# A change to a kernel

A Trainium2 kernel in raw Bass. Each change is traced through the code before it is run; then its result is given, and at the end why.

## The inputs

From the reference program:

~~~python
kernel_name = 'mk_xattn_ffn_d4_seqx_r8_3784f4'
~~~

The reference program's inputs, by name, type and shape:

~~~text
x: float32 [8, 256, 128]
ctx_1024: float32 [8, 512, 128]
fside_BxS2_0: float32 [8, 512]
mask_Bx1xSxS2_ik0: int32 [8, 1, 256, 512]
mask_BxS2_bf1: bool [8, 512]
L0_ffn_router_w: float32 [16, 128]
L0_ffn_router_b: float32 [16]
L0_ffn_w1: float32 [512, 128]
L0_ffn_b1: float32 [512]
L0_ffn_w2: float32 [128, 512]
L0_ffn_b2: float32 [128]
L1_xattn_Wv: float32 [128, 128]
L1_xattn_Wk: float32 [128, 128]
L1_xattn_Wq: float32 [128, 128]
L1_xattn_Wo: float32 [128, 128]
L1_xattn_bo: float32 [128]
L1_ffn_norm1_w: float32 [128]
L1_ffn_w1: float32 [512, 128]
L1_ffn_act_scale: float32 [1]
L1_ffn_act_bias: float32 [1]
L1_ffn_norm2_w: float32 [512]
L1_ffn_w2: float32 [128, 512]
L2_xattn_Wq: float32 [1024, 128]
L2_xattn_Wkv: float32 [2048, 128]
L2_xattn_Wout: float32 [128, 1024]
L2_xattn_b_out: float32 [128]
L2_ffn_wqkv: float32 [2, 128, 1536]
L2_ffn_q_scale: float32 [2, 64]
L2_ffn_k_scale: float32 [2, 64]
L2_ffn_wo: float32 [2, 512, 128]
L2_ffn_ln_g: float32 [2, 128]
L2_ffn_ln_b: float32 [2, 128]
L2_ffn_w1: float32 [2, 128, 682]
L2_ffn_b1: float32 [2, 682]
L2_ffn_w2: float32 [2, 341, 128]
L2_ffn_b2: float32 [2, 128]
L3_xattn_wq: float32 [128, 128]
L3_xattn_bq: float32 [128]
L3_xattn_wk: float32 [128, 128]
L3_xattn_bk: float32 [128]
L3_xattn_wv: float32 [128, 128]
L3_xattn_bv: float32 [128]
L3_xattn_wo: float32 [128, 128]
L3_xattn_bo: float32 [128]
L3_ffn_clip_x: float32 [1]
L3_ffn_clip_down: float32 [1]
L3_ffn_w_gate: float32 [352, 128]
L3_ffn_w_up: float32 [352, 128]
L3_ffn_w_down: float32 [128, 352]
~~~

## The kernel

This version passes the check below. Parts that the changes do not touch are left out, as marked.

~~~python
import numpy as np
import concourse.bass as bass
from concourse import mybir
from contextlib import ExitStack
F32 = mybir.dt.float32
BF16 = mybir.dt.bfloat16
I32 = mybir.dt.int32
U8 = mybir.dt.uint8
ACT = mybir.ActivationFunctionType
ALU = mybir.AluOpType
AX = mybir.AxisListType
P = 128
B = 8
D = 128
S = 256
KV = 512
# ... lines 17 to 26 left out
        self.sem = ctx.enter_context(nc.semaphore(name))
        self.before = 0
# ... lines 29 to 59 left out
class Machine:
    def __init__(self, nc, ctx, dram):
# ... lines 62 to 104 left out
        self.max_spread = sig("max_spread")
# ... lines 106 to 160 left out
        self.step = sig("step")
# ... lines 162 to 165 left out
        self.consts = {}
def sbuf(m, ctx, name, shape, dt=F32):
    return ctx.enter_context(m.nc.sbuf_tensor(name, shape, dt))
def psum(m, ctx, name, shape, dt=F32):
    return ctx.enter_context(m.nc.psum_tensor(name, shape, dt))
CONSTS = [("minus_half", 64), ("ident", P), ("spread4", 4 * P), ("spread2", 8 * P),
          ("ones", P), ("band", 3 * P), ("shift", P), ("last", P),
# ... lines 173 to 175 left out
def load_constants(m, ctx):
    nc, d = m.nc, m.dram
    widths = dict(CONSTS)
    c = sbuf(m, ctx, "consts", [P, sum(widths.values())])
    m.consts_bf = sbuf(m, ctx, "consts_bf", [P, sum(widths[n] for n in CONSTS_BF)], BF16)
    at = at_bf = 0
    for name, w in CONSTS:
        m.consts[name] = c[:, at:at + w]
        if name == CONSTS_BF[0]:
            m.consts_source = c[:, at:at + m.consts_bf.shape[1]]
        if name in CONSTS_BF:
            m.consts[name + "_bf"] = m.consts_bf[:, at_bf:at_bf + w]
            at_bf += w
        at += w
    with nc.Block() as block:
        @block.sync
        def _(sp):
            sp.dma_start(m.x, d["x"].rearrange("(t p) d -> p t d", p=P)).then_inc(m.loaded.sem, 16)
            sp.dma_start(c[:, 0:FIRST_CONSTS], d["consts"][:, 0:FIRST_CONSTS]).then_inc(m.loaded.sem, 16)
            sp.dma_start(c[:, FIRST_CONSTS:], d["consts"][:, FIRST_CONSTS:]).then_inc(m.tables_loaded.sem, 16)
# ... lines 196 to 212 left out
class Norm:
    def __init__(self, m, ctx, tiles, tag, buffers=2, dummies=0):
# ... lines 215 to 243 left out
    def pool(self, pool, b):
        m, half = self.m, self.tiles // 2
        for w in range(2):
            pool.wait_ge(*m.var_eps.after(2 * b + w + 1))
            pool.tensor_tensor(self.rs[:, w * half:w * half + half], self.ve[:, w * half:w * half + half],
                               m.consts["minus_half"][:, 0:half], ALU.pow).then_inc(m.row_rstd.sem, 1)
# ... lines 250 to 253 left out
def l0_cross_attention(m):
    nc, d, x, k = m.nc, m.dram, m.x, m.consts
    with ExitStack() as ctx:
        sb = lambda name, shape, dt=F32: sbuf(m, ctx, f"{name}_l0x", shape, dt)
# ... lines 258 to 266 left out
        ring = Ring([psum(m, ctx, f"ring{n}_l0x", [P, 512]) for n in range(2)], m.filled, m.drained, 0, lead=TURNS)
        first = lambda f: (0, 0, f - ring.lead)
        s_ps = [psum(m, ctx, f"s_ps{j}_l0x", [P, KV]) for j in range(TPB)]
        t_ps = [psum(m, ctx, f"t_ps{j}_l0x", [P, KV]) for j in range(TPB)]
        y_ps = [psum(m, ctx, f"y_ps{u}_l0x", [P, TPB * D]) for u in range(2)]
        with nc.Block() as block:
# ... lines 273 to 287 left out
            def _(dve):
# ... lines 289 to 294 left out
                with dve.Fori(0, PAIRS) as i:
                    for u in range(2):
                        b = 2 * i + u
                        for j in range(TPB):
                            dve.wait_ge(*m.turned.after(TPB * b + j + 1))
                            dve.tensor_copy(pT[j][:].rearrange("p c t -> p (c t)"), t_ps[j][:]).then_inc(m.turned_copied.sem, 1)
# ... lines 301 to 305 left out
                        for j in range(TPB):
                            ins = dve.scalar_tensor_tensor(out=x[:, TPB * b + j, :], in0=y_ps[u][:, j * D:(j + 1) * D],
# ... lines 308 to 332 left out
            def _(pe):
# ... lines 334 to 343 left out
                with pe.Fori(0, PAIRS) as i:
                    for u in range(2):
                        b = 2 * i + u
                        pe.wait_ge(*m.streamed[1 - u].after(32 * (i + u + 1)))
                        for j in range(TPB):
                            pe.wait_ge(*m.probs_ready.after(TPB * b + j + 1))
                            pe.wait_ge(*m.turned_copied.after(TPB * b + j - 1))
                            for c in range(CPB):
                                ins = pe.transpose(t_ps[j][:, c * P:(c + 1) * P], probs[j][:, c * P:(c + 1) * P], k["ident"])
                            ins.then_inc(m.turned.sem, 1)
                            scores(i + u, 1 - u, j)
                        pe.wait_ge(*m.pv_copied.after(b - 1))
                        for j in range(TPB):
                            pe.wait_ge(*m.turned_copied.after(TPB * b + j + 1))
                            for c in range(CPB):
                                ins = pe.matmul(y_ps[u][:, j * D:(j + 1) * D], pT[j][:, c, :], rows[:, bass.ds(CPB * b + c, 1), :],
                                                start=(c == 0), stop=(c == CPB - 1))
                        ins.then_inc(m.pv_done.sem, 1)
        norm.close(1)
        ring.close()
        for s, n in ((m.streamed[0], 32 * (PAIRS + 1)), (m.streamed[1], 32 * PAIRS), (m.zeroed, 1), (m.h_moved, B + 2),
# ... lines 365 to 370 stand in the diff
        if pe is not None:
            pe.wait_ge(*m.normed.after(4 * f + 4))
            pe.wait_ge(*ring.free(*at))
            for j in range(4):
                ins = pe.transpose(ring.bank(*at[1:])[:, j * P:(j + 1) * P], src[:, 4 * f + j, :], m.consts["ident"])
            ins.then_inc(ring.fills(*at[1:]), 1)
        if act is not None:
            act.wait_ge(*ring.full(*at))
            act.activation(dst[:, f * 512:(f + 1) * 512], ring.bank(*at[1:])[:], ACT.Copy).then_inc(ring.drains(*at[1:]), 1)
def l0_block_ffn(m):
    nc, d, x, k = m.nc, m.dram, m.x, m.consts
    pairs = m.first_pairs = FirstPairs(m)
    m.first_bits = FirstBits(m, pairs)
    keys = m.first_keys = FirstKeys(m, "l1x", biased=False)
    keys.takes(d["L1_xattn_Wk"])
    NB, TOP, HC = 16, 4, 4
    LOW, CHOSEN = -3.0e38, 3.0e38
    T, BT = B * S, 512
    STEPS, TS = T // BT, BT // P
    with ExitStack() as ctx:
        sb = lambda name, shape, dt=F32: sbuf(m, ctx, f"{name}_l0f", shape, dt)
# ... lines 392 to 406 left out
        ring = Ring([psum(m, ctx, f"ring{n}_l0f", [P, BT]) for n in range(4)], m.filled, m.drained, HC // 2, lead=TURNS + 1)
        first = lambda f: (0, 0, f - ring.lead)
        yT_ps = [psum(m, ctx, f"yT_ps{u}_l0f", [P, BT]) for u in range(2)]
        y_ps = [psum(m, ctx, f"y_ps{u}_l0f", [P, BT]) for u in range(2)]
        assert STEPS == PAIRS
        with nc.Block() as block:
# ... lines 413 to 430 left out
            def _(dve):
# ... lines 432 to 459 left out
                with dve.Fori(0, STEPS // 2) as i:
                    for u in range(2):
                        dve.wait_ge(*m.turned.after(2 * i + u + 1))
                        tiles = x[:, bass.ds(TS * (2 * i + u), TS), :]
                        dve.tensor_tensor(tiles, y_ps[u][:].rearrange("p (t d) -> p t d", d=D), tiles, ALU.add)\
# ... lines 465 to 467 left out
            def _(act):
                turn_all(m, None, act, ring, first, None, xnT)
                keys.scalar(act, [t[:] for t in y_ps])
# ... lines 471 to 486 left out
            def _(pe):
                turn_all(m, pe, None, ring, first, norm.xn[0], None)
                keys.tensor(pe, [t[:] for t in y_ps])
# ... lines 490 to 504 left out
                for w in range(2):
# ... lines 506 to 508 left out
                    for j in range(NT // 2):
                        ins = pe.transpose(bank[0:NB, j * P:(j + 1) * P], chosen[:, w * NT // 2 + j, :], k["ident_bf"])
# ... lines 511 to 513 left out
                with pe.Fori(0, STEPS) as i:
                    for c in range(HC):
                        pe.wait_ge(*ring.free(i, 0, SPREAD + c))
                        pe.matmul(ring.bank(0, SPREAD + c)[:], k["spread4_bf"][:, c * P:(c + 1) * P], chosenT[:, bass.ds(i * BT, BT)],
                                  start=True, stop=True).then_inc(ring.fills(0, SPREAD + c), 1)
                with pe.Fori(0, STEPS // 2) as i:
# ... lines 520 to 526 left out
                    for u in range(2):
# ... lines 528 to 530 left out
                        for t in range(TS):
                            ins = pe.transpose(y_ps[u][:, t * D:(t + 1) * D], yT[u][:, t * P:(t + 1) * P], k["ident"])
# ... lines 533 to 547 left out
class FirstKeys:
    STACK = [(0, 0, 0), (8, 0, 1), (16, 1, 0), (24, 1, 1), (32, 0, 2), (40, 2, 0)]
    def __init__(self, m, tag, biased):
        self.held = ExitStack()
        sb = lambda name, shape, dt=F32: sbuf(m, self.held, f"{name}_{tag}_first", shape, dt)
# ... lines 553 to 561 left out
        self.ones = sb("ones", [3, KV], BF16)
# ... lines 563 to 581 left out
    def move(self, sp):
# ... lines 583 to 586 left out
        for b in range(2):
            if b == 0:
                sp.wait_ge(*self.ones_set)
                for kT in self.kT:
                    for r in (self.ones_row, 64 + self.ones_row):
                        sp.dma_start(kT[r:r + 3, :, :], self.ones[:].unsqueeze(1).to_broadcast([3, HEADS // 2, KV]))\
# ... lines 593 to 620 left out
    def gpsimd(self, pool):
        m = self.m
        pool.memset(self.zero[:], 0.0).then_inc(m.first_keys_zeroed.sem, 1)
        pool.memset(self.ones[:], 1.0).then_inc(m.first_keys_ones.sem, 1)
# ... lines 625 to 641 left out
def pair_attention(m, tag, wq, wk, wv, wo, bo, bq=None, bk=None, bv=None, mask=None, mask_t=None, key_bias=None, follow=None):
    nc, d, x, k = m.nc, m.dram, m.x, m.consts
# ... lines 644 to 672 left out
    with ExitStack() as ctx:
        sb = lambda name, shape, dt=F32: sbuf(m, ctx, f"{name}_{tag}", shape, dt)
# ... lines 675 to 709 left out
        st_ps = [psum(m, ctx, f"st_ps{n}_{tag}", [P, 2, 512]) for n in range(2)]
        s_ps = [psum(m, ctx, f"s_ps{n}_{tag}", [P, KV]) for n in range(2)]
        pv_ps = psum(m, ctx, f"pv_ps_{tag}", [P, 512])
        misc = psum(m, ctx, f"misc_{tag}", [P, 512])
# ... lines 714 to 729 left out
        with nc.Block() as block:
            @block.sync
            def _(sp):
# ... lines 733 to 760 left out
                def set_ones(n):
                    for w in range(2):
                        if n == 2:
                            sp.dma_start(kT[n][64 * w + R1:64 * w + R2, :, :], first.ones[:].unsqueeze(1).to_broadcast([3, PP, KV]))\
                                .then_inc(m.stack_landed[n].sem, 16)
                        if biased:
                            sp.dma_start(q[n][64 * w + 48:64 * w + 51, :, :], first.ones[:, 0:S].unsqueeze(1).to_broadcast([3, PP, S]))\
# ... lines 768 to 899 left out
            def _(dve):
# ... lines 901 to 950 left out
                if bv is not None:
                    dve.wait_ge(*m.loaded.after(NLOAD))
                    dve.tensor_scalar(bv_all[:], k["ones"], bv_s[:, 0:1], None, ALU.mult).then_inc(m.ready_made.sem, 1)
# ... lines 954 to 1043 left out
            def _(pe):
                def fill(job, b, half):
# ... lines 1046 to 1065 left out
                    if job == MX:
                        pe.wait_ge(*m.max_split.after(2 * b + half + 1))
                        for j in range(TPB):
                            ins = pe.matmul(misc[0:24, j * P:(j + 1) * P], mparts[:, j].rearrange("p w r n -> p (w r n)"), k["ident_bf"],
# ... lines 1070 to 1082 left out
                def mask_scores(t, j):
# ... lines 1084 to 1088 left out
                    for w in range(2):
                        pe.matmul(st_ps[j][:, w, :], k["ident_bf"], maskT_b[b % 2][:, 2 * j:2 * j + 2, :].rearrange("p c t -> p (c t)"),
# ... lines 1091 to 1134 left out
                if bv is None:
                    pe.matmul(misc[:, 0:D], k["ones"][0:1, :], bo_s[:], start=True, stop=True).then_inc(m.bo_turned.sem, 1)
                else:
                    pe.wait_ge(*m.ready_made.after(2))
                    pe.matmul(misc[:, 0:D], k["ones"][0:1, :], bo_s[:], start=True, stop=False)
# ... lines 1140 to 1173 left out
class FirstPairs:
    def __init__(self, m):
        self.held = ExitStack()
        sb = lambda name, shape, dt=F32: sbuf(m, self.held, f"{name}_l2x_first", shape, dt)
# ... lines 1178 to 1180 left out
    def extend(self):
        sb = lambda name, shape, dt=F32: sbuf(self.m, self.held, f"{name}_l2x_first", shape, dt)
# ... lines 1183 to 1204 left out
class FirstBits:
    EPS_NORM, EPS_Q, QMAX = 1e-8, 1e-5, 127.0
# ... lines 1207 to 1226 left out
    def power(self, pool, b):
        m, cols = self.m, slice(TPB * b, TPB * (b + 1))
        pool.wait_ge(*m.out_eps.after(b + 1))
        pool.tensor_tensor(self.rs[:, cols], self.ve[:, cols], m.consts["minus_half"][:, 0:TPB], ALU.pow).then_inc(m.out_rstd.sem, 1)
    def square_power(self, pool, b):
        m, cols = self.m, slice(TPB * b, TPB * (b + 1))
        pool.wait_ge(*m.bits_squares.after(b + 1))
        pool.tensor_tensor(self.rr[:, cols], self.ms[:, cols], m.consts["minus_half"][:, 0:TPB], ALU.pow).then_inc(m.bits_powers.sem, 1)
# ... lines 1235 to 1271 left out
    def scales(self, dve, b):
# ... lines 1273 to 1278 left out
        dve.tensor_scalar(am, am, self.EPS_Q, None, ALU.max).then_inc(m.bits_step.sem, 1)
# ... lines 1280 to 1295 left out
class FirstLocal:
    SHIFT, TURN, QK, V = 0, 1, 2, 2 + 2 * TPB
    JOBS = V + TPB
    def __init__(self, m, pairs):
        NH, HD = 8, 64
        self.held = ExitStack()
        sb = lambda name, shape, dt=F32: sbuf(m, self.held, f"{name}_l2a_first", shape, dt)
# ... lines 1303 to 1315 left out
    def load(self, sp, layer):
        m, d = self.m, self.m.dram
        sp.dma_start(self.wqkv[:], d["L2_ffn_wqkv"][layer]).then_inc(m.local_loaded.sem, 16)
        for w, name in enumerate(("L2_ffn_q_scale", "L2_ffn_k_scale")):
            sp.dma_start(self.scales[:, w, :], d[name][layer].partition_broadcast(P)).then_inc(m.local_loaded.sem, 16)
    def fill(self, pe, n, out, empty):
        m, k = self.m, self.m.consts
# ... lines 1323 to 1350 left out
    def power(self, pool, j):
        m, cols = self.m, slice(j * 2 * self.NH, (j + 1) * 2 * self.NH)
        pool.wait_ge(*m.local_squares_ready.after(j + 1))
        pool.tensor_tensor(self.rn[:, cols], self.ssc[:, cols], m.consts["minus_half"][:, 0:2 * self.NH], ALU.pow).then_inc(m.local_powers.sem, 1)
    def tables(self, dve):
        m, k, HD = self.m, self.m.consts, self.HD
# ... lines 1357 to 1398 left out
def wide_attention(m):
    nc, d, x, k = m.nc, m.dram, m.x, m.consts
# ... lines 1401 to 1423 left out
    before = [(XT, 0, 0), (Q, 0, 0)]
# ... lines 1425 to 1429 left out
    with ExitStack() as ctx:
        sb = lambda name, shape, dt=F32: sbuf(m, ctx, f"{name}_l2x", shape, dt)
# ... lines 1432 to 1449 left out
        inv_rest, nothing = sb("inv_rest", [P, TPB * HEADS]), sb("nothing", [P, TPB * HEADS])
# ... lines 1451 to 1456 left out
        ring = [psum(m, ctx, f"ring{n}_l2x", [P, 512]) for n in range(RING)]
        s_ps = [psum(m, ctx, f"s_ps{n}_l2x", [P, KV]) for n in range(2)]
        t_ps = [psum(m, ctx, f"t_ps{n}_l2x", [P, KV]) for n in range(2)]
        bank = lambda job: ring[number[job] % RING]
# ... lines 1461 to 1473 left out
        with nc.Block() as block:
# ... lines 1475 to 1523 left out
            def _(dve):
# ... lines 1525 to 1605 left out
                for b in range(B):
                    for s in range(STEPS):
# ... lines 1608 to 1611 left out
                        for c in (2 * s, 2 * s + 1):
# ... lines 1613 to 1616 left out
                            dve.tensor_copy(pT[g % 2][:, hh, :, j * P:(j + 1) * P], t_ps[c % 2][:].rearrange("p (c t) -> p c t", t=P))\
# ... lines 1618 to 1680 left out
            def _(pe):
                def fill(job):
# ... lines 1683 to 1728 left out
                    if f == SUMS:
                        for j in range(TPB):
                            ins = pe.matmul(out[0:3 * HEADS, j * P:(j + 1) * P], inv_parts[:, j].rearrange("p r h -> p (r h)"), k["ident_bf"],
# ... lines 1732 to 1740 left out
                                                stop=(g == NG - 1))
                    ins.then_inc(fills(job), 1)
                def scores(b, s):
                    if s == 0 and b > 0:
                        for of in queries(b):
                            pe.wait_ge(*empty(of))
                    if (b, s) > (0, 0):
                        pe.wait_ge(*m.max_ready.after(UNITS * b + 2 * s))
                    if (b, s) == (0, 1):
                        for of in between:
                            pe.wait_ge(*empty(of))
                    for n in (2 * s, 2 * s + 1):
                        g, j, hh = unit(n)
                        rows = slice(hd * hh, hd * (hh + 1))
                        pe.matmul(s_ps[n % 2][:], q[b % 2][rows, g, j * P:(j + 1) * P], kT[b % 2][rows, g, :], start=True, stop=True)\
                            .then_inc(m.scores_ready.sem, 1)
                def turn_probs(b, s):
                    pe.wait_ge(*m.probs_ready.after(UNITS * b + 2 * s + 2))
                    for n in (2 * s, 2 * s + 1):
                        if (b, s) > (0, 0):
                            pe.wait_ge(*m.unit_copied[n % 2].after(STEPS * b + s))
# ... lines 1762 to 1767 stand in the diff
                scores(0, 0)
                for job in between:
                    fill(job)
                for b in range(B):
                    for s in range(STEPS):
                        if ahead(b, s)[0] < B:
                            scores(*ahead(b, s))
                        turn_probs(b, s)
                        for job in steps[b, s]:
                            fill(job)
                for job in behind:
                    fill(job)
        for n in range(RING):
            for s in (m.filled[n], m.drained[n]):
                s.before += len(range(n, len(jobs), RING))
        for s, n in ((m.loaded, 16), (m.step, 1), (m.ready_made, 1), (m.mask_landed[0], 16), (m.bias_loaded, 16),
                     (m.row_stats, NT), (m.row_moments, NT), (m.var_eps, 2), (m.row_rstd, 2), (m.normed, NT),
                     (m.streamed[0], 16 * (B // 2 - 1)), (m.streamed[1], 16 * (B // 2)), (m.mask_ready, B),
                     (m.bias_added, B), (m.scores_ready, UNITS * B), (m.max_ready, UNITS * B), (m.probs_ready, UNITS * B), (m.turned, UNITS * B),
                     (m.unit_copied[0], STEPS * B), (m.unit_copied[1], STEPS * B),
# ... lines 1788 to 1795 left out
class FirstQuant:
    I, QMAX = 352, 127.0
    ROWS = [min(P, 352 - c * P) for c in range(-(-352 // P))]
    NC, LAST = len(ROWS), ROWS[-1]
    def __init__(self, m):
        local, NC, I = m.local, self.NC, self.I
# ... lines 1802 to 1809 left out
        def cut(*shape):
            size = int(np.prod(shape))
            piece = m.first_pairs.wq[:, at[0]:at[0] + size]
            at[0] += size
            return piece if len(shape) == 1 else piece.rearrange("p (a b) -> p a b", b=shape[-1])
# ... lines 1815 to 1827 left out
        m, x, step = self.m, self.m.x, self.m.quant_step
# ... lines 1829 to 1850 left out
    def weights(self, dve, part):
# ... lines 1852 to 1854 left out
        step = m.quant_step
# ... lines 1856 to 1890 left out
        if part == 7 + 2 * NC:
            dve.tensor_scalar(self.diag, m.consts["ident"], dscale, None, ALU.mult).then_inc(m.quant_ready.sem, 1)
    def power(self, pool, b):
        m, cols = self.m, slice(TPB * b, TPB * (b + 1))
        pool.wait_ge(*m.out_eps.after(b + 1))
        pool.tensor_tensor(self.rs[:, cols], self.ve[:, cols], m.consts["minus_half"][:, 0:TPB], ALU.pow).then_inc(m.out_rstd.sem, 1)
# ... lines 1897 to 1908 left out
def l1_bit_ffn(m):
    nc, d, x, k = m.nc, m.dram, m.x, m.consts
    H = 512
    HC = H // P
    STEPS = 4
    TS = NT // STEPS
    EPS_NORM, EPS_Q, QMAX = FirstBits.EPS_NORM, FirstBits.EPS_Q, FirstBits.QMAX
    pairs, bits = m.first_pairs, m.first_bits
    pairs.extend()
    with ExitStack() as ctx:
        sb = lambda name, shape, dt=F32: sbuf(m, ctx, f"{name}_l1f", shape, dt)
        w, am_x = bits.w, bits.am
        wq = sb("wq", [P, 2, H], BF16)
        n2w = sb("n2w", [P, H])
        gain, offset = sb("gain", [P, 1]), sb("offset", [P, 1])
        wsum, wmean, wscale = sb("wsum", [P, 2]), sb("wmean", [P, 2]), sb("wscale", [P, 2])
        cc_x, ss, ms, rr, am, iv, qs, cc = [sb(name, [P, NT]) for name in ("cc_x", "ss", "ms", "rr", "am", "iv", "qs", "cc")]
        junk = sb("junk", [P, TS, H])
        xqT = sb("xqT", [P, NT * P], BF16)
        h, hr, hq = sb("h", [P, NT, H]), sb("hr", [P, NT, H]), sb("hq", [P, NT, H], BF16)
        hqT = sb("hqT", [P, NT, H], BF16)
# ... lines 1930 to 1936 stand in the diff
        for i in range(STEPS):
            jobs += [("hidden", TS * i + j) for j in range(TS)]
            lo = (VALUES if i < 2 else KEYS)[0] + TS * (i % 2)
            jobs += [("pairs", n) for n in range(lo, lo + TS)]
        number = {job: n for n, job in enumerate(jobs)}
        with nc.Block() as block:
            @block.sync
            def _(sp):
                for dst, src in ((n2w[:], d["L1_ffn_norm2_w"][0, :].partition_broadcast(P)),
                                 (gain[:], d["L1_ffn_act_scale"][0, :].partition_broadcast(P)),
                                 (offset[:], d["L1_ffn_act_bias"][0, :].partition_broadcast(P))):
                    sp.dma_start(dst, src).then_inc(m.loaded.sem, 16)
                pairs.sync(sp)
                sp.wait_ge(*m.first_pairs_loaded.after(48))
                pairs.sync_queries(sp)
                sp.wait_ge(*m.loaded.after(48))
            @block.gpsimd
            def _(pool):
                bits.power(pool, B - 1)
                bits.square_power(pool, B - 1)
                for i in range(STEPS):
# ... lines 1958 to 1961 left out
            def _(dve):
                def quantise_hidden(i):
# ... lines 1964 to 1969 left out
                    dve.tensor_tensor(r, r, n2w[:].unsqueeze(1).to_broadcast([P, TS, H]), ALU.mult).then_inc(m.step.sem, 1)
                    dve.wait_ge(*m.squares_summed.after(TS * (i + 1)))
                    dve.tensor_scalar(small(ms), small(ss), 1.0 / H, EPS_NORM, ALU.mult, ALU.add).then_inc(m.squares_ready.sem, 1)
# ... lines 1973 to 1978 left out
                    dve.tensor_scalar(small(am), small(am), EPS_Q, None, ALU.max).then_inc(m.step.sem, 1)
                    dve.wait_ge(*m.step.after(at + 5))
                    dve.reciprocal(small(iv), small(am)).then_inc(m.step.sem, 1)
                    dve.tensor_scalar(small(cc), small(am), 1.0 / QMAX, wmean[:, 1:2], ALU.mult, ALU.mult).then_inc(m.scales_ready.sem, 1)
                    dve.wait_ge(*m.step.after(at + 6))
                    dve.scalar_tensor_tensor(out=small(qs), in0=small(iv), scalar=QMAX, in1=small(rr), op0=ALU.mult, op1=ALU.mult).then_inc(m.step.sem, 1)
                    dve.wait_ge(*m.step.after(at + 7))
                    for j in range(TS * i, TS * (i + 1)):
                        dve.tensor_scalar(hr[:, j, :], hr[:, j, :], qs[:, j:j + 1], MAGIC, ALU.mult, ALU.add).then_inc(m.step.sem, 1)
                    dve.wait_ge(*m.step.after(at + 7 + TS))
                    dve.tensor_scalar(hq[:, rows, :], r, MAGIC, QMAX, ALU.subtract, ALU.min).then_inc(m.hidden_quantised.sem, 1)
                def add_output(i):
                    dve.wait_ge(*m.pv_done.after(i + 1))
                    dve.wait_ge(*m.scales_ready.after(2 + i + 1))
                    for j in range(TS):
                        t = TS * i + j
                        ins = dve.scalar_tensor_tensor(out=x[:, t, :], in0=y_ps[:, j * D:(j + 1) * D], scalar=cc[:, t:t + 1], in1=x[:, t, :],
                                                       op0=ALU.mult, op1=ALU.add)
                    ins.then_inc(m.x_updated.sem, 1)
                def scale_inputs(lo, hi):
                    dve.tensor_scalar(cc_x[:, lo:hi], am_x[:, lo:hi], 1.0 / QMAX, wmean[:, 0:1], ALU.mult, ALU.mult).then_inc(m.scales_ready.sem, 1)
                dve.tensor_reduce(wsum[:], w, AX.X, ALU.add, apply_absolute_value=True).then_inc(m.ready_made.sem, 1)
                bits.scales(dve, B - 2)
# ... lines 2002 to 2008 stand in the diff
                for n in range(2):
                    dve.tensor_scalar(w[:, n, :], w[:, n, :], wscale[:, n:n + 1], MAGIC, ALU.mult, ALU.add).then_inc(m.step.sem, 1)
                dve.wait_ge(*m.step.after(4))
                dve.tensor_scalar(w, w, MAGIC, 1.0, ALU.subtract, ALU.min).then_inc(m.step.sem, 1)
                dve.wait_ge(*m.step.after(5))
                dve.tensor_scalar(wq[:], w, -1.0, None, ALU.max).then_inc(m.ready_made.sem, 1)
                scale_inputs(0, 2 * TPB * 3)
                bits.round(dve, B - 2)
                for offset_of in (6, 7, 8, 10, 12):
                    bits.vector(dve, B - 1, offset_of)
                bits.scales(dve, B - 1)
                bits.round(dve, B - 1)
                scale_inputs(2 * TPB * 3, NT)
                dve.wait_ge(*m.loaded.after(48))
                quantise_hidden(0)
                for i in range(1, STEPS):
                    quantise_hidden(i)
                    add_output(i - 1)
                add_output(STEPS - 1)
                dve.wait_ge(*m.x_updated.after(STEPS))
            @block.scalar
            def _(act):
                def copy_inputs(f):
                    act.wait_ge(*m.x_turned.after(f + 1))
                    act.activation(xqT[:, f * 512:(f + 1) * 512], t_ps[f % 2][:, 0:256].bitcast(BF16), ACT.Copy).then_inc(m.turned_copied.sem, 1)
# ... lines 2034 to 2060 left out
                def copy_hidden(i):
                    for u in range(2):
                        act.wait_ge(*m.turned.after(2 * i + u + 1))
                        act.activation(hqT[:, TS * i + 2 * u:TS * i + 2 * u + 2, :].rearrange("p t n -> p (t n)"), t_ps[u][:].bitcast(BF16), ACT.Copy)\
# ... lines 2065 to 2082 left out
            def _(pe):
                def turn_inputs(f):
# ... lines 2085 to 2087 left out
                    for j in range(TS):
                        ins = pe.transpose(t_ps[f % 2][:].bitcast(BF16)[:, j * P:(j + 1) * P], bits.xq[:, TS * f + j, :], k["ident_bf"])
# ... lines 2090 to 2105 left out
                        pairs.product(pe, jobs[n][1], ring[n % TS][:]).then_inc(m.filled[n % TS].sem, 1)
                def turn_hidden(i):
                    pe.wait_ge(*m.hidden_quantised.after(i + 1))
                    for u in range(2):
                        pe.wait_ge(*m.turned_copied.after(2 * i + u + 3))
                        for j in range(2):
                            for c in range(HC):
                                ins = pe.transpose(t_ps[u][:].bitcast(BF16)[:, (j * HC + c) * P:(j * HC + c + 1) * P],
                                                   hq[:, TS * i + 2 * u + j, c * P:(c + 1) * P], k["ident_bf"])
                        ins.then_inc(m.turned.sem, 1)
                def output(i):
                    if i:
                        pe.wait_ge(*m.x_updated.after(i))
                    for u in range(2):
                        pe.wait_ge(*m.turned_copied.after(4 + 2 * i + u + 1))
                        for j in range(2):
                            t = 2 * u + j
                            for c in range(HC):
                                ins = pe.matmul(y_ps[:, t * D:(t + 1) * D], hqT[:, TS * i + t, c * P:(c + 1) * P],
                                                wq[:, 1, c * D:(c + 1) * D], start=(c == 0), stop=(c == HC - 1))
                    ins.then_inc(m.pv_done.sem, 1)
# ... lines 2127 to 2150 stand in the diff
        bits.close()
        for s, n in ((m.loaded, 48), (m.ready_made, 2), (m.max_spread, 1), (m.step, SETUP + ROW_STEPS * STEPS),
                     (m.squares_ready, STEPS), (m.powers_ready, STEPS), (m.scales_ready, 2 + STEPS),
                     (m.squares_summed, NT), (m.h_squared, STEPS), (m.hidden_quantised, STEPS), (m.x_turned, 4), (m.turned, 2 * STEPS),
                     (m.turned_copied, 4 + 2 * STEPS), (m.pv_done, STEPS), (m.x_updated, STEPS)):
            s.before += n
        for s in m.filled[0:TS] + m.drained[0:TS]:
            s.before += len(jobs) // TS
def shift_tokens(m, pe, dve, act, ring, first, hb):
    x, k = m.x, m.consts
    half, tiles = D // 2, NT // 2
    if dve is not None:
        dve.tensor_copy(hb[:, :, 0:half], x[:, :, 0:half]).then_inc(m.unshifted.sem, 1)
    for w in range(2):
        at = first(w)
        bank = ring.bank(*at[1:])[:].rearrange("p (t e) -> p t e", e=half)
        if pe is not None:
            pe.wait_ge(*ring.free(*at))
            pe.matmul(bank, k["shift"], x[:, tiles * w:tiles * (w + 1), half:D], start=True, stop=False)
            pe.matmul(bank[:, 1:tiles:2, :], k["last"], x[:, tiles * w:tiles * (w + 1):2, half:D], start=False, stop=True)\
                .then_inc(ring.fills(*at[1:]), 1)
# ... lines 2172 to 2174 left out
def local_attention(m, layer):
    nc, d, x, k = m.nc, m.dram, m.x, m.consts
# ... lines 2177 to 2202 left out
    with ExitStack() as ctx:
        sb = lambda name, shape, dt=F32: sbuf(m, ctx, f"{name}_l2a{layer}", shape, dt)
# ... lines 2205 to 2215 left out
        inv, inv_rest, nothing = [sb(n, [P, TPB * NH]) for n in ("inv", "inv_rest", "nothing")]
# ... lines 2217 to 2222 left out
        ring = Ring([psum(m, ctx, f"ring{n}_l2a{layer}", [P, 512]) for n in range(RING)], m.filled, m.drained, PER,
# ... lines 2224 to 2226 left out
        s_ps = [psum(m, ctx, f"s_ps{n}_l2a{layer}", [P, 512]) for n in range(DEEP)]
        t_ps = [psum(m, ctx, f"t_ps{n}_l2a{layer}", [P, 512]) for n in range(2)]
# ... lines 2229 to 2242 left out
        with nc.Block() as block:
            @block.sync
            def _(sp):
                sp.dma_start(wo[:], d["L2_ffn_wo"][layer].rearrange("(g p) n -> p g n", p=P)).then_inc(m.loaded.sem, 16)
                if layer == 1:
# ... lines 2248 to 2290 left out
            def _(dve):
# ... lines 2292 to 2347 left out
                def attend(i, u, left=2):
                    b = 2 * i + u
                    at = lambda f: turn(i, u, f)
                    for s in range(STEPS):
# ... lines 2352 to 2357 left out
                        dve.tensor_copy(pT[s % 2][:, 0].rearrange("p c t -> p (c t)"), t_ps[0][:, 0:BAND]).then_inc(m.unit_copied[0].sem, 1)
# ... lines 2359 to 2382 left out
            def _(act):
# ... lines 2384 to 2442 left out
                def attend(i, u, left=2):
                    b = 2 * i + u
                    for s in range(STEPS):
                        act.wait_ge(*ring.full(*group_before(i, u, s)))
                        act.wait_ge(*m.turned.after(NH * b + 2 * s + 2))
                        act.activation(pT[s % 2][:, 1].rearrange("p c t -> p (c t)"), t_ps[1][:, 0:BAND], ACT.Copy).then_inc(m.unit_copied[1].sem, 1)
# ... lines 2449 to 2466 left out
            def _(pe):
                def fill(i, u, f, at, prepares=None, unused=False):
# ... lines 2469 to 2494 left out
                    elif f == SUMS:
                        pe.wait_ge(*m.inv_split.after(b + 1))
                        pe.wait_ge(*ring.free(*at))
                        for j in range(TPB):
                            ins = pe.matmul(bank[0:3 * HEADS, j * P:(j + 1) * P], inv_parts[:, j].rearrange("p r h -> p (r h)"), k["ident_bf"],
# ... lines 2500 to 2512 left out
                                ins = pe.matmul(bank[:, j * D:(j + 1) * D], o[1 - u][:, g, j * P:(j + 1) * P], wo[:, g, :], start=(g == 0),
                                                stop=(g == NG - 1))
                    else:
                        of, g = (1 - u, NG - 1) if f == LAST else (u, f - GROUP)
                        for copied in m.unit_copied:
                            pe.wait_ge(*copied.after(STEPS * b + (0 if f == LAST else g + 1)))
                        pe.wait_ge(*ring.free(*at))
                        for c in range(TPB):
                            for hh in range(2):
                                rows = slice(HD * hh, HD * (hh + 1))
                                vc = v[of][:, c, (2 * g + hh) * HD:(2 * g + hh + 1) * HD]
                                if c == 0:
                                    ins = pe.matmul(bank[rows, 0:S], vc, pT[g % 2][:, hh, 0:2, :].rearrange("p c t -> p (c t)"),
                                                    start=True, stop=False)
                                else:
                                    ins = pe.matmul(bank[rows, P:S], vc, pT[g % 2][:, hh, 2, :], start=False, stop=True)
                    ins.then_inc(ring.fills(*at[1:]), 1)
                def scores(i, u, g):
                    halves = [(s_ps[hh], slice(HD * hh, HD * (hh + 1))) for hh in range(2)]
                    for out, rows in halves:
# ... lines 2533 to 2538 stand in the diff
                    pe.wait_ge(*ring.empty(*prepared(0, f)))
                scores(0, 0, 0)
                for w in range(SHIFTS):
                    at, tiles = shifted(w), of_rest(w)
                    pe.wait_ge(*ring.free(*at))
                    out = ring.bank(*at[1:])[:, 0:REST // 2 * D // 2].rearrange("p (t e) -> p t e", e=D // 2)
                    pe.matmul(out, k["shift"], x[:, tiles, D // 2:D], start=True, stop=False)
                    pe.matmul(out[:, 1:REST // 2:2, :], k["last"], x[:, tiles.start:tiles.stop:2, D // 2:D], start=False, stop=True)\
                        .then_inc(ring.fills(*at[1:]), 1)
                pe.wait_ge(*m.unshifted.after(1))
                for w in range(SHIFTS):
                    pe.wait_ge(*ring.empty(*shifted(w)))
                for f in range(TURNS):
                    at = turned(f)
                    pe.wait_ge(*ring.free(*at))
                    for j in range(4):
                        ins = pe.transpose(ring.bank(*at[1:])[:, j * P:(j + 1) * P], hb[:, 2 * TPB + 4 * f + j, :], k["ident"])
                    ins.then_inc(ring.fills(*at[1:]), 1)
                pe.wait_ge(*m.loaded.after(16))
                pe.wait_ge(*m.zeroed.after(10))
                pe.wait_ge(*m.ready_made.after(2))
                def attend(i, u, left=2):
                    b = 2 * i + u
                    for s in range(STEPS):
# ... lines 2563 to 2569 left out
                        for n in (2 * s, 2 * s + 1):
                            pe.wait_ge(*m.unit_copied[n % 2].after(STEPS * b + s))
                            for c in range(3):
                                ins = pe.transpose(t_ps[n % 2][:, c * P:(c + 1) * P], probs[n % (2 * DEEP)][:, c * P:(c + 1) * P], k["ident"])
# ... lines 2574 to 2592 left out
def gelu_ffn(m, layer, total=None):
    nc, d, x, k = m.nc, m.dram, m.x, m.consts
    keys = m.first_keys if layer == 0 else None
    if keys:
        keys.takes(d["L3_xattn_wk"], d["L3_xattn_bk"], d["time_bias"])
    local = m.local if layer == 0 else None
# ... lines 2599 to 2601 left out
    T, BT = B * S, 512
# ... lines 2603 to 2605 left out
    with ExitStack() as ctx:
        sb = lambda name, shape, dt=F32: sbuf(m, ctx, f"{name}_l2f{layer}", shape, dt)
# ... lines 2608 to 2619 left out
        ring = [psum(m, ctx, f"ring{n}_l2f{layer}", [P, BT]) for n in range(RING)]
        turn_ps = [psum(m, ctx, f"turn_ps{u}_l2f{layer}", [P, BT]) for u in range(2)]
        y_ps = [psum(m, ctx, f"y_ps{u}_l2f{layer}", [P, BT]) for u in range(2)]
# ... lines 2623 to 2631 left out
        bank = lambda n: ring[n % RING]
# ... lines 2633 to 2639 left out
        with nc.Block() as block:
            @block.sync
            def _(sp):
                sp.dma_start(w1[:], d["L2_ffn_w1"][layer]).then_inc(m.loaded.sem, 16)
                for dst, src in ((lg, d["L2_ffn_ln_g"]), (lb, d["L2_ffn_ln_b"])):
                    sp.dma_start(dst[:], src[layer].rearrange("(p o) -> p o", o=1)).then_inc(m.loaded.sem, 16)
                for c, r in enumerate(ROWS):
                    for w in range(2):
                        lo = w * HID + c * P
                        sp.dma_start(b1[0:r, w, c:c + 1], d["L2_ffn_b1"][layer, lo:lo + r].rearrange("(p o) -> p o", o=1))\
                            .then_inc(m.loaded.sem, 16)
                sp.dma_start(b2[:], d["L2_ffn_b2"][layer].partition_broadcast(P)).then_inc(m.bias_loaded.sem, 16)
                for c, r in enumerate(ROWS):
                    sp.dma_start(w2[0:r, c, :], d["L2_ffn_w2"][layer, c * P:c * P + r, :]).then_inc(m.qk_loaded.sem, 16)
# ... lines 2654 to 2668 left out
            def _(dve):
# ... lines 2670 to 2693 left out
                def add_output(i):
                    dve.wait_ge(*m.bias_added.after(i + 1))
                    dve.wait_ge(*m.pv_done.after(i + 1))
                    dve.tensor_tensor(x[:, tiles(i), :], y_ps[i % 2][:].rearrange("p (t d) -> p t d", d=D), x[:, tiles(i), :], ALU.add)\
# ... lines 2698 to 2736 left out
            def _(act):
                def copy_turned(i):
                    act.wait_ge(*m.x_turned.after(i + 1))
                    act.activation(hT[:, cols(i)], turn_ps[i % 2][:], ACT.Identity, bias=lb[:, 0:1], scale=lg[:, 0:1])\
# ... lines 2741 to 2760 left out
                for i in range(NB):
# ... lines 2762 to 2769 left out
                    if keys and i == 0:
                        keys.scalar(act, [t[:] for t in y_ps])
            @block.tensor
            def _(pe):
                def turn(i):
# ... lines 2775 to 2777 left out
                    for j in range(TB):
                        ins = pe.transpose(turn_ps[i % 2][:, j * P:(j + 1) * P], hn[:, TB * i + j, :], k["ident"])
# ... lines 2780 to 2783 left out
                        pe.wait_ge(*m.turned_copied.after(i + 1))
                    for w, lo in ((0, HID), (1, 0)):
                        n = number(i, c, w)
                        pe.wait_ge(*free(n))
                        pe.matmul(bank(n)[0:r, :], w1[:, lo + c * P:lo + c * P + r], hT[:, cols(i)], start=True, stop=True).then_inc(fills(n), 1)
                def output(i):
                    for c in range(NC):
                        pe.wait_ge(*empty(number(i, c, 1)))
                    if i >= 2:
                        pe.wait_ge(*m.x_updated.after(i - 1))
                    if i == 0:
                        pe.wait_ge(*m.qk_loaded.after(16 * NC))
                        if keys:
                            pe.wait_ge(*m.first_keys_copied.after(2))
                    for t in range(TB):
                        for c, r in enumerate(ROWS):
                            ins = pe.matmul(y_ps[i % 2][:, t * D:(t + 1) * D], prod[0:r, c, (TB * i + t) * P:(TB * i + t + 1) * P], w2[0:r, c, :],
                                            start=(c == 0), stop=(c == NC - 1))
                    ins.then_inc(m.pv_done.sem, 1)
                for i in range(NB):
# ... lines 2804 to 2809 stand in the diff
                    for n in behind.get((i, c), ()):
                        at = index[LOCAL, n]
                        if n == local.SHIFT:
                            pe.wait_ge(*m.x_updated.after(1))
                        pe.wait_ge(*free(at))
                        local.fill(pe, n, bank(at), empty_local).then_inc(fills(at), 1)
                for i in range(NB):
                    hidden(i, 0)
                    fill_local(i, 0)
                    hidden(i, 1)
                    fill_local(i, 1)
                    if i + 1 < NB:
                        turn(i + 1)
                    hidden(i, 2)
                    fill_local(i, 2)
                    if keys and i == 0:
                        keys.tensor(pe, [t[:] for t in y_ps])
# ... lines 2827 to 2832 stand in the diff
            local.close()
        for n in range(RING):
            for s in (m.filled[n], m.drained[n]):
                s.before += len(range(n, len(jobs), RING))
        for s, n in ((m.loaded, 16 * (3 + 2 * NC)), (m.bias_loaded, 16), (m.qk_loaded, 16 * NC), (m.unshifted, NB), (m.row_stats, NT),
                     (m.row_moments, NT), (m.var_eps, NB), (m.row_rstd, NB), (m.normed, NT), (m.x_turned, NB), (m.turned_copied, NB),
                     (m.bias_added, NB), (m.pv_done, NB), (m.x_updated, NB), (m.step, NB if total is not None else 0)):
            s.before += n
def l2_local_transformer(m):
    x = m.x
    m.first_keys = FirstKeys(m, "l3x", biased=True)
    m.x, m.y_padded = m.local.y, m.local.y_padded
    for layer in range(2):
        local_attention(m, layer)
        gelu_ffn(m, layer, total=x if layer == 1 else None)
    m.x = x
def l3_quantised_ffn(m):
    nc, d, x, k = m.nc, m.dram, m.x, m.consts
    quant = m.first_quant
    I, ROWS, NC, LAST, QMAX = quant.I, quant.ROWS, quant.NC, quant.LAST, quant.QMAX
    T, BT = B * S, 512
    NB, TB = T // BT, BT // P
    with ExitStack() as ctx:
        sb = lambda name, shape, dt=F32: sbuf(m, ctx, f"{name}_l3f", shape, dt)
# ... lines 2857 to 2866 left out
        g_ps = [psum(m, ctx, f"g_ps{c}_l3f", [P, BT]) for c in range(NC)]
        u_ps = [psum(m, ctx, f"u_ps{c}_l3f", [P, BT]) for c in range(NC)]
        y_ps = [psum(m, ctx, f"y_ps{u}_l3f", [P, BT]) for u in range(2)]
        w_bank, wd_bank, d_bank, max_banks = g_ps[0], g_ps[1], g_ps[2], (y_ps[1], y_ps[0])
        SCALED = 10
        with nc.Block() as block:
# ... lines 2873 to 2881 left out
            def _(dve):
                def find_scale(n, src, at):
# ... lines 2884 to 2886 left out
                    dve.wait_ge(*m.max_spread.after(n + 1))
# ... lines 2888 to 2916 left out
                def add_output(n):
# ... lines 2918 to 2921 left out
                    dve.tensor_tensor(part[u][:], y_ps[u][:].rearrange("p (t d) -> p t d", d=D),
# ... lines 2923 to 2949 left out
            def _(act):
                act.activation(sig[:], quant.clips, ACT.Sigmoid).then_inc(m.act_step.sem, 1)
                act.activation(hT[LAST:P, :, NC - 1, :], k["ones"][LAST:P, 0:1].unsqueeze(1).to_broadcast([P - LAST, NB, BT]), ACT.Copy, scale=0.0)\
# ... lines 2953 to 2963 left out
                def copy_turned(n):
                    act.wait_ge(*m.x_turned.after(n + 1))
                    act.activation(xqT[:, n * BT:(n + 1) * BT], y_ps[n % 2][:, 0:BT // 2].bitcast(BF16), ACT.Copy)\
# ... lines 2967 to 2984 left out
            def _(pe):
                bank = w_bank[:, 0:I].bitcast(BF16)
                for n in range(2):
                    for c, r in enumerate(ROWS):
                        ins = pe.transpose(bank[:, n * I + c * P:n * I + c * P + r], quant.wq[0:r, n, c, :], k["ident_bf"][0:r, 0:r])
                ins.then_inc(m.turned.sem, 1)
                bank = wd_bank[:, 0:NC * D // 2].bitcast(BF16)
                for c, r in enumerate(ROWS):
                    ins = pe.transpose(bank[0:r, c * D:(c + 1) * D], quant.wdq[:, c * P:c * P + r], k["ident_bf"])
                ins.then_inc(m.turned.sem, 1)
                def spread_max(n):
# ... lines 2996 to 2998 left out
                    pe.matmul(max_banks[n][:, P:P + 1], k["ones"][0:1, :], peak[0:1, n:n + 1], start=True, stop=True)\
                        .then_inc(m.max_spread.sem, 1)
                def turn(n):
# ... lines 3002 to 3004 left out
                    bank = y_ps[n % 2][:, 0:BT // 2].bitcast(BF16)
                    for j in range(TB):
                        ins = pe.transpose(bank[:, j * P:(j + 1) * P], xq[:, TB * n + j, :], k["ident_bf"])
# ... lines 3008 to 3023 left out
                pe.matmul(d_bank[:, 0:D], k["ones"], quant.diag, start=True, stop=True)
                pe.wait_ge(*m.turned_copied.after(3 + NB))
                spread_max(1)
                for n in range(NB):
# ... lines 3028 to 3031 left out
                    for t in range(TB):
                        for c, r in enumerate(ROWS):
                            ins = pe.matmul(y_ps[u][:, t * D:(t + 1) * D], hq[0:r, n, c, t * P:(t + 1) * P],
                                            wdT[0:r, c, :], start=(c == 0), stop=(c == NC - 1))
                    ins.then_inc(m.pv_done.sem, 1)
        for s, n in ((m.loaded, 16 * NB), (m.step, SCALED + 3), (m.act_step, 2), (m.zeroed, 1), (m.turned, 2), (m.turned_copied, 3 + NB),
                     (m.row_max, 2), (m.max_turned, 2), (m.max_found, 2), (m.max_spread, 2), (m.x_quantised, NB),
# ... lines 3039 to 3053 left out
def shape_constants():
# ... lines 3055 to 3057 left out
    c["ones"] = np.ones((P, P), f)
# ... lines 3059 to 3080 left out
    sign = np.concatenate([-np.ones(32, f), np.ones(32, f)])
# ... lines 3082 to 3092 left out
def lay_out(inputs):
# ... lines 3094 to 3096 left out
    ctx = np.concatenate([i["ctx_1024"], np.zeros((AHEAD, KV, D), np.float32)]).reshape(-1, D)
# ... lines 3098 to 3118 left out
    a["consts"] = shape_constants()
    return {n: np.ascontiguousarray(v) for n, v in a.items()}
def kernel(**inputs):
# ... lines 3122 to 3125 left out
    dram = {n: nc.dram_tensor(f"in_{n}", v.shape, mybir.dt.from_np(v.dtype), kind="ExternalInput").ap()
# ... lines 3127 to 3131 left out
~~~

## The check

Each version is built for the chip and then run in the instruction-level simulator with its race detector on. The run must end, and the outputs must be finite and agree with the reference within bounds. A version can fail by a data race, a semaphore race, a deadlock, NaN or inf, wrong values, a read of memory that it has not written, or a refusal by the build. The simulator fills memory that was never written with NaN and refuses most reads of bytes that still belong to an earlier tile.

## Change 1, to the kernel above

~~~diff
--- before.py
+++ after.py
@@ -365,6 +365,10 @@
                      (m.scores_ready, NT + TPB), (m.max_ready, NT + TPB), (m.probs_ready, NT + TPB), (m.turned, NT),
                      (m.turned_copied, NT), (m.sums_inverted, B), (m.pv_done, B), (m.pv_copied, B)):
             s.before += n
+def stay_awake(m, pe, out, n):
+    k = m.consts
+    for i in range(n):
+        pe.matmul(out, k["ident_bf"], k["spread4_bf"][:, 0:out.shape[1]], start=(i == 0), stop=(i == n - 1))
 def turn_all(m, pe, act, ring, first, src, dst, at0=0):
     for f in range(NT // 4):
         at = first(at0 + f)
@@ -1762,6 +1766,7 @@
                         for c in range(CPB):
                             ins = pe.transpose(t_ps[n % 2][:, c * P:(c + 1) * P], probs[n % 4][:, c * P:(c + 1) * P], k["ident"])
                         ins.then_inc(m.turned.sem, 1)
+                stay_awake(m, pe, t_ps[1][:], 5)
                 for job in before:
                     fill(job)
                 pe.wait_ge(*empty((Q, 0, 0)))
@@ -1930,7 +1935,7 @@
         ring = [psum(m, ctx, f"ring{j}_l1f", [P, H]) for j in range(TS)]
         t_ps = [psum(m, ctx, f"t_ps{j}_l1f", [P, 512]) for j in range(2)]
         y_ps = psum(m, ctx, "y_ps_l1f", [P, TS * D])
-        w_ps = psum(m, ctx, "w_ps_l1f", [P, 2])
+        w_ps = psum(m, ctx, "w_ps_l1f", [P, 512])
         SETUP, ROW_STEPS = 5, 7 + TS
         VALUES, KEYS = (pairs.JOBS // 2, pairs.JOBS), (0, pairs.JOBS // 2)
         jobs = []
@@ -2002,7 +2007,7 @@
                 for offset_of in (0, 1, 2, 3):
                     bits.vector(dve, B - 1, offset_of)
                 dve.wait_ge(*m.max_spread.after(1))
-                dve.tensor_scalar(wmean[:], w_ps[:], 1.0 / (H * D), EPS_Q, ALU.mult, ALU.max).then_inc(m.step.sem, 1)
+                dve.tensor_scalar(wmean[:], w_ps[:, 0:2], 1.0 / (H * D), EPS_Q, ALU.mult, ALU.max).then_inc(m.step.sem, 1)
                 dve.wait_ge(*m.step.after(1))
                 dve.reciprocal(wscale[:], wmean[:]).then_inc(m.step.sem, 1)
                 dve.wait_ge(*m.step.after(2))
@@ -2127,24 +2132,29 @@
                 turn_inputs(0)
                 turn_inputs(1)
                 pe.wait_ge(*m.ready_made.after(1))
-                pe.matmul(w_ps[:], k["ones"], wsum[:], start=True, stop=True).then_inc(m.max_spread.sem, 1)
+                pe.matmul(w_ps[:, 0:2], k["ones"], wsum[:], start=True, stop=True).then_inc(m.max_spread.sem, 1)
+                idle = w_ps[:, 128:512]
+                stay_awake(m, pe, idle, 9)
                 pe.wait_ge(*m.ready_made.after(2))
                 hidden(0)
                 project_pairs(0)
                 turn_inputs(2)
                 turn_inputs(3)
                 hidden(1)
+                stay_awake(m, pe, idle, 16)
                 turn_hidden(0)
                 project_pairs(1)
                 hidden(2)
                 output(0)
                 turn_hidden(1)
                 project_pairs(2)
+                stay_awake(m, pe, idle, 10)
                 hidden(3)
                 output(1)
                 turn_hidden(2)
                 project_pairs(3)
                 output(2)
+                stay_awake(m, pe, idle, 16)
                 turn_hidden(3)
                 output(3)
         pairs.close()
@@ -2533,6 +2543,7 @@
                         pe.matmul(out[:, 0:P], q[u][rows, g, 0:P], kT[u][rows, g, 0:P], start=True, stop=True)
                     for out, rows in halves:
                         pe.matmul(out[:, TILES[1]], q[u][rows, g, P:S], kT[u][rows, g, 64:S], start=True, stop=True).then_inc(m.scores_ready.sem, 1)
+                stay_awake(m, pe, t_ps[0][:], 6 * layer)
                 for b, f in AHEAD_OF_LOOP:
                     fill(-1, 1, f, prepared(b, f), prepares=b)
                 for f in range(TURN, V):
@@ -2804,6 +2815,7 @@
                     out = bank(i)[:, 0:TB * half].rearrange("p (t e) -> p t e", e=half)
                     pe.matmul(out, k["shift"], x[:, tiles(i), half:D], start=True, stop=False)
                     pe.matmul(out[:, 1:TB:2, :], k["last"], x[:, TB * i:TB * (i + 1):2, half:D], start=False, stop=True).then_inc(fills(i), 1)
+                stay_awake(m, pe, y_ps[1][:], 8)
                 turn(0)
                 pe.wait_ge(*m.loaded.after(16 * (3 + 2 * NC)))
                 def fill_local(i, c):
@@ -2827,6 +2839,7 @@
                     if i > 0:
                         output(i - 1)
                 output(NB - 1)
+                stay_awake(m, pe, turn_ps[0][:], 8)
         if keys:
             keys.close()
         if local:
~~~

### Trace

1. The hunks, in order.
- New `stay_awake(m, pe, out, n)`: `n` matmuls of `ident_bf` by `spread4_bf` into `out`, with no wait and no increment.
- `wide_attention`: 5 of them into `t_ps[1][:]`, before the `before` jobs.
- `l1_bit_ffn`: `w_ps` grows from `[P, 2]` to `[P, 512]`.
- `l1_bit_ffn`, DVE: `w_ps[:]` becomes `w_ps[:, 0:2]`.
- `l1_bit_ffn`, PE: the spread matmul writes `w_ps[:, 0:2]`; `idle = w_ps[:, 128:512]`; bursts of 9, 16, 10 and 16 into `idle`.
- `local_attention`: `6 * layer` into `t_ps[0][:]`.
- `gelu_ffn`: 8 into `y_ps[1][:]` before `turn(0)`, and 8 into `turn_ps[0][:]` after `output(NB - 1)`.

2. Legality of the new instruction. `ident_bf` is 128x128 bf16 and stationary. `spread4_bf` is 4 * 128 = 512 columns, sliced to 512 or 384. The output is fp32 PSUM of at most 512 columns, which is one bank. Both operand names are used by the passing code (`k["spread4_bf"][:, c * P:(c + 1) * P]` in `l0_block_ffn`, `k["ident_bf"]` in many places), so they exist under those names. `consts_bf` is filled by the setup, and earlier layers read it on the PE, so no new site reads unwritten SBUF. For `layer == 0` the count is 0 and the loop body never runs. The form is legal.

3. PSUM space in `l1_bit_ffn`. `NT` is 8 * 256 / 128 = 16, so `TS` = 4. `ring` holds 4 tensors of 512 fp32 (4 banks), `t_ps` 2 banks, `y_ps` 4 * 128 = 512 fp32 (1 bank), and `w_ps` now 512 fp32 (1 bank). The sum is 8 banks, 16384 bytes per partition, exactly the PSUM size. No other PSUM tensor is printed in this scope. It fits with nothing to spare.

4. `wide_attention`, `t_ps[1]`. Could the burst overwrite live data, or meet a reader? The first printed writer of `t_ps[1]` is `turn_probs(0, 0)` with n = 1, on the same PE queue after the burst. DVE reads `t_ps[c % 2]` as a copy of turned probabilities, which can exist only after that transpose. PE writes land in issue order, so the dummy product is overwritten before `turned` is raised. The burst has no concurrent reader.

5. `local_attention`, `t_ps[0]`, layer 1: 6 matmuls. Readers are the DVE copy `t_ps[0][:, 0:BAND]` and, for the other bank, ACT. ACT waits on `turned.after(NH * b + 2 * s + 2)`, a count that only later transposes raise. The DVE wait is left out, but its data comes from the same transposes. Each transpose is queued after the burst, so the burst is over when its count appears.

6. `gelu_ffn`, `y_ps[1]`, 8 matmuls before `turn(0)`. The first later PE users are `keys.tensor(pe, [t[:] for t in y_ps])` at i = 0 in layer 0, and `output(1)`. ACT's `keys.scalar` on these banks consumes what `keys.tensor` makes; DVE's `add_output(1)` waits `pv_done.after(2)`. Both follow the burst on the PE queue. This closes for the printed lines.

7. `gelu_ffn`, `turn_ps[0]` after `output(NB - 1)`. `NB` = 2048 / 512 = 4. The last `turn` into bank 0 is `turn(2)`, read by `copy_turned(2)`, which brings `turned_copied` to 3. `hidden(3, 0)` contains `pe.wait_ge(*m.turned_copied.after(i + 1))`, that is 4, under a condition that is left out. ACT copies in order, so the read of bank 0 is then over. No semaphore follows this burst, yet the next writer from the PE is behind it on the same in-order queue, and data read later by another engine is signalled by a later matmul. What the block's exit waits for is not printed, so nothing is charged here.

8. `l1_bit_ffn`, the first burst. PE program:
- `pe.wait_ge(*m.ready_made.after(1))`
- `pe.matmul(w_ps[:, 0:2], ...).then_inc(m.max_spread.sem, 1)`
- `stay_awake(m, pe, idle, 9)`
- `pe.wait_ge(*m.ready_made.after(2))`

DVE program: `dve.wait_ge(*m.max_spread.after(1))`, then `dve.tensor_scalar(wmean[:], w_ps[:, 0:2], ...)`. Does anything order the DVE read with the nine matmuls? `max_spread` rises when the spread matmul completes, and nine writes to `w_ps[:, 128:512]` follow with no wait between. The wait that shows DVE has finished the read, `ready_made.after(2)`, comes from the `wq` operation several DVE steps later and stands after the burst. Hence the read is unordered against all nine.

9. Do they touch the same memory? The bytes differ: columns 0 to 1 are bytes 0 to 7, and columns 128 to 511 are bytes 512 to 2047. `[P, 512]` fp32 is 2048 bytes, so with the 8-bank layout of step 3 both lie in one bank, over all 128 partitions and so in every quadrant. The Trainium skill's PSUM page says a TensorE write and a VectorE read in one bank and quadrant at the same time raise `PSUM_COLLISION`, also at disjoint columns, and that guarding goes by bank and quadrant, not by address. Before the change the PE touched this bank once, ahead of `max_spread`, so no pair was open.

10. Could timing always keep them apart? Before the wait DVE runs `bits.scales(dve, B - 2)` and `bits.vector` at offsets 0 to 3, whose bodies are mostly left out. The burst is nine 384-column matmuls; at the TensorE page's cold rate of N / 1.2 ns that is about 2.9 us. DVE may arrive inside that window or after it. No semaphore decides, so even a late arrival is unordered.

11. Is the value in columns 0 to 1 harmed otherwise? The first dummy has `start=True`, which clears the written bits of the whole bank but not its data. No later matmul accumulates onto columns 0 to 1. The value survives if no collision occurs.

12. The later bursts of 16, 10 and 16. Each follows `pe.wait_ge(*m.ready_made.after(2))`. The second increment of `ready_made` is on `wq`, after DVE waited `step.after(1)`, which the `wmean` operation raised. So the only reader of `w_ps` has finished. These bursts close.

13. Weighing. No new wait or increment exists, so no count shifts and no deadlock appears; operands are legal and PSUM fits. One fault stands: the nine matmuls into `w_ps[:, 128:512]` beside the DVE read of `w_ps[:, 0:2]`, in one bank with no order between them. A detector that works per bank reports it; a purely byte-wise one would let it by. The forecast is a data race in the form of a PSUM bank conflict, in `l1_bit_ffn`.

Verdict before the run: it fails with a data race (chance of passing: 32 in 100).

### Result

The version failed with a data race.

~~~text
PsumBankConflict: PSUM bank conflict (core 0): DVE READ(w_ps_l1f) and the earlier PE WRITE(w_ps_l1f) both use PSUM bank 7, partitions 0-31, and nothing orders them: the earlier instruction is PE instruction #2021 and engine DVE is only synchronized with PE instructions through #2012.
Prior Instruction I-6294 :  PE Matmult out=[dt.float32@w_ps_l1f_set+128:[[512, 128], [1, 384]]] in=[dt.bfloat16@consts_bf_set+128:[[1664, 128], [1, 384]], dt.bfloat16@consts_bf_set:[[1664, 128], [1, 128]]] start_tensor_calc=False stop_tensor_calc=True tile_size=(128, 128) tile_position=(0, 0) 
Current Instruction I-5950 : DVE TensorScalarPtr wait:S[max_spread]>=3 out=[dt.float32@wmean_l1f_set:[[2, 128], [1, 2]]] in=[dt.float32@w_ps_l1f_set:[[512, 128], [1, 2]], 0.0000152587890625, 0.00001] op0=AluOpType.mult reverse0=False op1=AluOpType.max reverse1=False apply_transpose=False is_tensor_scalar_addr=False is_scalar_tensor_tensor=False is_tensor_tensor_scan=False negate_second_output=False  update:S[step]++1
~~~

## Trying a fix

Step 8 found it: #2012 is the spread matmul, and #2021, the ninth of `stay_awake(m, pe, idle, 9)`, shares bank 7 with the `wmean` read. That burst needs a bank without readers then; `y_ps` keeps it before `ready_made.after(2)`.

~~~diff
--- before.py
+++ after.py
@@ -2135,5 +2135,5 @@
                 pe.matmul(w_ps[:, 0:2], k["ones"], wsum[:], start=True, stop=True).then_inc(m.max_spread.sem, 1)
                 idle = w_ps[:, 128:512]
-                stay_awake(m, pe, idle, 9)
+                stay_awake(m, pe, y_ps[:, 128:512], 9)
                 pe.wait_ge(*m.ready_made.after(2))
                 hidden(0)
~~~

`y_ps` fills its own bank, and its printed reader, `add_output(0)`, waits for `pv_done` from `output(0)`, queued behind the burst. Each output group there opens with `start=True`, so no dummy product survives. The three later bursts stay in `idle`, behind `ready_made.after(2)`. No count or space total changes. The risk is a left-out use of `y_ps`, or a second conflict at a burst in another layer that this error hid. Chance of passing: 88 in 100.

The patched version passed the check.

The run confirms that the burst in `y_ps` and the three left in `idle` pass together; the patched version was not run on a chip. The patch cures the fault: the burst leaves the bank of the `wmean` read, no wait is added, and all nine matmuls keep their place. Nothing of the change is given up. No run tested a burst alone.

## Why change 1 failed

The rule is on the Trainium skill's PSUM page: guard by bank and quadrant, not by address. Before the change, the last PE write to the bank of `w_ps` was the one that raised `max_spread`, so that single wait covered the DVE read.

A chip can be harmed when the accesses overlap: the page reports status 1004 and mostly wrong data for the reader. Whether they overlap here was not run.

The trace in hindsight. Steps 8 and 9 decided it, and both hold. Recounted: 4 + 2 + 1 + 1 = 8 banks, 9 * 384 / 1.2 = 2880 ns, and bytes 512 to 2047, all as stated. The result settles the doubt in step 13: the detector works by bank, since the columns it prints are disjoint. The other bursts, kept in the patched version, were not reported there, in line with steps 4 to 7 and 12. Step 7 rested on a condition and a block exit that are left out, steps 4 and 5 on left-out DVE waits, step 6 on the left-out bodies of `keys.scalar` and `keys.tensor`, and step 2 on an unprinted fill of `consts_bf`.

To carry over. When dummy matmuls are added into spare columns of a PSUM tensor, check every other engine's access to that whole bank and quadrant. A semaphore raised before the dummies does not order a reader against them.
